# A change to a kernel

A Trainium2 kernel in raw Bass. Each change is traced through the code before it is run; then its result is given, and at the end why.

## The inputs

The reference program's inputs, by name, type and shape:

~~~text
L0_attn_x: float32 [32, 256, 128]
L0_attn_Wkqv: float32 [16, 128, 264]
L0_attn_bkqv: float32 [16, 264]
L0_attn_Wp: float32 [128, 128]
L0_attn_bp: float32 [128]
L0_ffn_gate_w: float32 [16, 128]
L0_ffn_e_bias: float32 [16]
L0_ffn_gate_proj: float32 [16, 64, 128]
L0_ffn_up_proj: float32 [16, 64, 128]
L0_ffn_down_proj: float32 [16, 128, 64]
L0_ffn_shared_gate_w: float32 [64, 128]
L0_ffn_shared_up_w: float32 [64, 128]
L0_ffn_shared_down_w: float32 [128, 64]
L1_attn_wq: float32 [128, 128]
L1_attn_wk: float32 [128, 128]
L1_attn_wv: float32 [128, 128]
L1_attn_wo: float32 [128, 128]
L1_ffn_w1: float32 [128, 512]
L1_ffn_b1: float32 [512]
L1_ffn_w2: float32 [512, 128]
L1_ffn_b2: float32 [128]
~~~

## The kernel

This version passes the check below. Parts that the changes do not touch are left out, as marked.

~~~python
from contextlib import ExitStack
import concourse.bass as bass
from concourse import mybir
ALU = mybir.AluOpType
ACT = mybir.ActivationFunctionType
F32 = mybir.dt.float32
BF16 = mybir.dt.bfloat16
F32R = mybir.dt.float32r
AX_X = mybir.AxisListType.X
P = 128
H = 16
DH = P // H
N = 256
TB = N // P
# ... lines 15 to 25 left out
CHUNK = 512
TC = CHUNK // P
# ... lines 28 to 35 left out
def after(engine, semaphore, count):
    if isinstance(count, int) and count <= 0:
        return
    engine.wait_ge(semaphore, count)
# ... lines 40 to 52 left out
def load_and_fold(nc, io, keep, tiles):
    with ExitStack() as stack:
# ... lines 55 to 72 left out
        bank = [m.ps(f"prep{i}", [P, 512]) for i in range(8)]
# ... lines 74 to 77 left out
        x_in = [m.sem(f"x_in{half}") for half in range(2)]
        ones_set, rounded = m.sem("ones_set"), m.sem("rounded")
        split, hi_done = m.sem("fold_split"), m.sem("weights_rounded")
# ... lines 81 to 124 left out
        with nc.Block() as block:
            @block.sync
            def _(sp):
                sp.dma_start(keep.ident, io["consts"][:, C_IDENT:C_IDENT + P]).then_inc(ident_in, 16)
# ... lines 129 to 215 left out
            def _(act):
# ... lines 217 to 220 left out
                for n, (kind, parts, cols, items, dst) in enumerate(jobs):
# ... lines 222 to 226 left out
                    if kind == ROUND:
                        src = src.rearrange("p (a b) -> p a b", a=dst[0].shape[1])
                        nc.scalar.copy(dst[0], src).then_inc(hi_done, 1)
# ... lines 230 to 234 left out
                    else:
                        src = src.rearrange("p (a b) -> p a b", a=dst.shape[1])
                        nc.scalar.copy(dst, src).then_inc(read_by_act, 1)
# ... lines 238 to 241 left out
            def _(dve):
# ... lines 243 to 255 left out
                for n, (kind, parts, cols, items, dst) in enumerate(jobs):
# ... lines 257 to 267 left out
                    if kind == ROUND:
                        hi, lo = dst
                        his += 1
                        dve.wait_ge(hi_done, his)
# ... lines 272 to 303 left out
def causal_attention(nc, keep, batches):
    pairs = batches // 2
    PT = 2 * TB
# ... lines 307 to 315 left out
    with ExitStack() as stack:
        m = Names(nc, stack)
        xh = m.sb("xh0", [P, PT, P])
        xTs = m.sb("xTs0", [P, W2])
# ... lines 320 to 338 left out
        o_ps = m.ps("o_ps0", [P, 512])
        misc = m.ps("misc0", [P, 512])
        set_up, cleared, stats_done = m.sem("set_up"), m.sem("cleared"), m.sem("stats_done1")
        v_cleared, var_done, mv_kept = m.sem("v_cleared0"), m.sem("var_done1"), m.sem("mv_kept1")
        xh_done, xh_turned, xTs_done = m.sem("xh_done"), m.sem("xh_turned"), m.sem("xTs_done")
# ... lines 344 to 348 left out
        o_copied, o_turned, rec_done, attn_done = m.sem("o_copied"), m.sem("o_turned"), m.sem("rec_done"), m.sem("attn_done")
        attn_turned, attnT_done, proj_ready, res_done = m.sem("attn_turned"), m.sem("attnT_done"), m.sem("proj_ready"), m.sem("res_done")
# ... lines 351 to 361 left out
        def pe_turn_x(pe, p):
            pe.wait_ge(xh_done, (p + 1) * PT)
            after(pe, res_done, p - 1)
            for t in range(PT):
                last = nc.tensor.transpose(misc[:, t * P:(t + 1) * P], xh[:, t, :], keep.ident)
            last.then_inc(xh_turned, 1)
# ... lines 368 to 424 left out
        def pe_turn_back(pe, p, t, makes):
            pe.wait_ge(o_copied, (p + 1) * GROUPS)
# ... lines 427 to 443 left out
        def act_xT(act, p):
            act.wait_ge(xh_turned, p + 1)
            after(act, v_ready, p)
            after(act, x_split, p)
            nc.scalar.copy(xTs[:, :], misc[:, :]).then_inc(xTs_done, 1)
# ... lines 449 to 453 left out
        def act_fold(act, p, h):
            act.wait_ge(g_ready, p * H + h + 1)
            after(act, g_split, p * H + h - 1)
            nc.scalar.copy(g_all[:, h % 2, :], g_ps[:, :]).then_inc(g_taken, 1)
        def act_exp(act, p, s):
# ... lines 459 to 461 left out
            for q in range(4 if kind == 0 else 2):
                at = slice(q, q + 1) if kind == 0 else slice(2 * q, 2 * q + 2)
# ... lines 464 to 467 left out
        def act_attnT(act, p):
            act.wait_ge(attn_turned, p + 1)
            after(act, proj_ready, p)
            nc.scalar.copy(attnT[:, :], misc[:, :]).then_inc(attnT_done, 1)
# ... lines 472 to 474 left out
        def pool_split_x(pool, p, i):
            pool.wait_ge(xTs_done, p + 1)
            after(pool, s_ready, (p - 1) * SLOTS)
            pool_round(x_hi[:, i, :], xTs[:, :]).then_inc(x_rounded, 1)
            pool.wait_ge(x_rounded, p + 1)
            pool.wait_ge(v_ready, p + 1)
            nc.gpsimd.tensor_tensor(x_lo[:, i, :], xTs[:, :], x_hi[:, i, :], ALU.subtract).then_inc(x_split, 1)
# ... lines 482 to 524 left out
        def dve_copy_o(dve, p, g):
            dve.wait_ge(pv_done, (p * GROUPS + g + 1) * 2)
            after(dve, o_turned, p * PT)
            nc.vector.tensor_copy(o[:, :, g, :], o_ps[:, :].rearrange("p (a n) -> p a n", a=2)).then_inc(o_copied, 1)
# ... lines 529 to 537 left out
        def dve_residual(dve, p):
# ... lines 539 to 541 left out
            nc.vector.tensor_tensor(xs, misc[:, :].rearrange("p (t d) -> p t d", t=PT), xs, ALU.add
                                    ).then_inc(res_done, 1)
# ... lines 544 to 562 left out
        END = pairs - 1
        with nc.Block() as block:
# ... lines 565 to 631 left out
            def _(pool):
                nc.gpsimd.memset(xh[:, :, P - 1:P], 1.0).then_inc(set_up, 1)
# ... lines 634 to 651 left out
            def _(dve):
# ... lines 653 to 655 left out
                def body(p, i, first, last):
                    for s in range(SLOTS):
                        if not first and s == PROJECT_AT + 1:
                            dve.wait_ge(res_done, p)
# ... lines 660 to 690 left out
                dve.wait_ge(res_done, pairs)
# ... lines 692 to 710 left out
def moe(nc, keep, tiles):
# ... lines 712 to 716 left out
    RING, LAG, PIECE, XRING = 3, 2, 2, 4
# ... lines 718 to 729 left out
    with ExitStack() as stack:
        m = Names(nc, stack)
        xh = m.sb("xh1", [P, 2, TC, P])
        xTs = m.sb("xTs1", [P, XRING, CHUNK])
# ... lines 734 to 763 left out
        misc = m.ps("misc1", [P, 512])
        y_ps = m.ps("y_ps", [P, 512])
        xh_done, xh_turned, xTs_done = m.sem("xh_done1"), m.sem("xh_turned1"), m.sem("xTs_done1")
# ... lines 767 to 773 left out
        down_done, res_done, stats_done = m.sem("down_done"), m.sem("res_done2"), m.sem("stats_done2")
        var_done, ahead_done = m.sem("var_done2"), m.sem("ahead_done")
        def pe_turn_x(pe, c):
            if c == 1:
                pe.wait_ge(ahead_done, TC)
            else:
                pe.wait_ge(xh_done, TC if c == 0 else c * TC)
                after(pe, l_copied, c)
            if c >= 4:
                pe.wait_ge(wT_done, c // 2)
            into = y_ps if c == 1 else misc
            for t in range(TC):
                last = nc.tensor.transpose(into[:, t * P:(t + 1) * P], xh[:, c % 2, t, :], keep.ident)
            last.then_inc(xh_turned, 1)
# ... lines 788 to 823 left out
        def act_xT(act, c):
            act.wait_ge(xh_turned, c + 1)
            after(act, x_split, c - XRING + 1)
            after(act, l_ready, c - XRING + 1)
            nc.scalar.copy(xTs[:, c % XRING, :], misc[:, :]).then_inc(xTs_done, 1)
        def act_logits(act, c):
            act.wait_ge(l_ready, c + 1)
            after(act, scored, c // 2 - 2)
            nc.scalar.copy(logits[:, c // 2 % 2, c % 2 * TC:(c % 2 + 1) * TC, :],
                           misc[:, 0:TC * E].rearrange("p (t e) -> p t e", t=TC)).then_inc(l_copied, 1)
# ... lines 834 to 841 left out
        def act_wT(act, r):
            act.wait_ge(w_turned, r + 1)
            after(act, w_written, 16 * r)
            nc.scalar.copy(wT[:, :], misc[0:2 * E, :]).then_inc(wT_done, 1)
        def act_round_x(act, c):
            wait_turned_copy(act, c)
            after(act, g_ready, (c - 1) * BLOCKS)
            nc.scalar.copy(x_hi[:, c % 2, :], xTs[:, c % XRING, :]).then_inc(x_rounded, 1)
        def pool_split_x(pool, c):
            pool.wait_ge(x_rounded, c + 1)
            nc.gpsimd.tensor_tensor(x_lo[:, c % 2, :], xTs[:, c % XRING, :], x_hi[:, c % 2, :], ALU.subtract
                                    ).then_inc(x_split, 1)
        def dve_route(dve, r, part):
# ... lines 855 to 868 left out
            if part == 0:
# ... lines 870 to 875 left out
                half = choice[:, :, :].rearrange("p t (q a) -> p (t q) a", a=2)
                hi2f = hi2[:, :, :, :].rearrange("p t g h -> p (t g h)")
                sum2f = sum2[:, :, :, :].rearrange("p t g h -> p (t g h)")
                v.tensor_tensor(hi2f, half[:, :, 0], half[:, :, 1], ALU.max)
                then(v.tensor_tensor(sum2f, half[:, :, 0], half[:, :, 1], ALU.add))
# ... lines 881 to 886 left out
            elif part < NG:
                group_ranks(part)
            elif part == 4:
# ... lines 890 to 895 left out
            elif part == 5:
# ... lines 897 to 899 left out
            elif part == 6:
# ... lines 901 to 906 left out
            elif part == 7:
# ... lines 908 to 910 left out
            else:
# ... lines 912 to 914 left out
                for i in range(2):
                    at = slice(i * TC, (i + 1) * TC)
                    last = v.scalar_tensor_tensor(out=weight[:, :, i, :], in0=test[:, at, :], scalar=SCALING,
                                                  in1=inv[:, at].unsqueeze(2).to_broadcast([P, TC, E]),
# ... lines 919 to 921 left out
        def dve_ahead(dve):
            for t in range(TC):
                n = TC + t
                nc.vector.tensor_scalar(xh[:, 1, t, :], keep.x[:, n, :], keep.rstd_col(n), keep.shift_col(n),
                                        ALU.mult, ALU.add).then_inc(ahead_done, 1)
            dve.wait_ge(xh_turned, 2)
            nc.vector.tensor_copy(xTs[:, 1, :], y_ps[:, :]).then_inc(ahead_done, 1)
        def dve_residual(dve, c):
            dve.wait_ge(down_done, (c + 1) * BLOCKS)
            xs = keep.x[:, c * TC:(c + 1) * TC, :]
            nc.vector.tensor_tensor(xs, y_ps[:, :].rearrange("p (t d) -> p t d", t=TC), xs, ALU.add).then_inc(res_done, 1)
        def dve_stats(dve, c):
            dve.wait_ge(res_done, c + 1)
# ... lines 935 to 940 left out
        with nc.Block() as block:
            @block.tensor
            def _(pe):
                for c in range(2):
                    pe_turn_x(pe, c)
                for c in range(2):
                    pe_logits(pe, c)
                for n in range(LAST):
# ... lines 949 to 960 left out
                    if n < 2:
                        pe_turn_x(pe, 2 + n)
# ... lines 963 to 967 left out
                    if n in turn_x_at:
                        pe_turn_x(pe, turn_x_at[n])
# ... lines 970 to 976 left out
            def _(act):
                act_norm(act, 0)
                act_xT(act, 0)
# ... lines 980 to 983 left out
                for c in (2, 3):
                    act_norm(act, c)
                    act_xT(act, c)
# ... lines 987 to 989 left out
                for n in range(LAST):
# ... lines 991 to 994 left out
                    if n - 1 in turn_x_at:
                        act_xT(act, turn_x_at[n - 1])
# ... lines 997 to 1075 left out
def hyperbolic_attention_and_mlp(nc, io, keep, y_dram, batches):
    GROUP = 4
    GROUPS = H // GROUP
    HP = H // 2
    PITCH = 64
    DROWS = 3 * DH + 4
    IROW, IROWS = 32, 6
    NORM_Q, NORM_K = 3 * DH, 3 * DH + 2
    W2 = 2 * N
    RING = 12
    TURN = 3
    PRODUCTS = (0, 1, 2, 3, 4, 5)
    SUMS_BEHIND = {5: (0, 2, 4)}
    ROWS_BY_SCALAR = (0, 3)
    EARLY_ROWS = 5
    VALUES_AT = (2, 3, 4, 5)
# ... lines 1092 to 1098 stand in the diff
        m = Names(nc, stack)
        xh = m.sb("xh3", [P, TB, P])
        xTs = m.sb("xTs3", [P, 2, N])
        sq = m.sb("sq", [P, TB, 2 * P])
        sides = m.sb("sides", [P, TB, 2, H])
        signs = m.sb("signs", [P, 2, TB, 2, H])
        rows = m.sb("rows", [P, 2, TB, H, PITCH], F32R)
        rowsT = m.sb("rowsT", [P, RING, 2, N], F32R)
        u = m.sb("u", [P, RING, 2 * W2])
        spare = m.sb("spare", [P, HP, 2 * W2])
        v = m.sb("v3", [P, TURN, TB, H, ROWS])
        o = m.sb("o3", [P, TURN, GROUPS, N])
        rec = m.sb("rec3", [P, TB, H])
        attn = m.sb("attn3", [P, TB, P])
        attnT = m.sb("attnT3", [P, N])
        part_stats = m.sb("part_stats3", [P, TURN, TB, 6])
        part_mv = m.sb("part_mv3", [P, TURN, TB, 2])
        eps = m.sb("eps4", [P, 1])
        std4 = m.sb("std4", [P, TURN, TB])
        rstd4 = m.sb("rstd4", [P, TURN, TB])
        xh4 = m.sb("xh4", [P, TURN, TB, P])
        hidden = m.sb("hidden", [P, WB, N])
# ... lines 1121 to 1128 left out
        o_ps = m.ps("o_ps3", [P, 512])
        r_ps = [m.ps(f"r_ps{n}", [P, 512]) for n in range(2)]
        misc = m.ps("misc3", [P, 512])
        spread = lambda at, n, form, **by: r_ps[1][:, at:at + n].rearrange(form, **by)
# ... lines 1133 to 1137 left out
        S_ = m.sem
        zeroed, v_cleared, stats_done = S_("zeroed"), S_("v_cleared"), S_("stats_done3")
        var_done = S_("var_done3")
        xh_done, xh_turned, xT_done, qkv_ready = S_("xh_done3"), S_("xh_turned3"), S_("xT_done3"), S_("qkv_ready")
        hi_done, qkv_taken = S_("hi_done"), S_("qkv_taken")
        norm2_done, gap_done = S_("norm2_done"), S_("gap_done")
        sides_done, inverse_done, masked_done, far_done = S_("sides_done"), S_("inverse_done"), S_("masked_done"), S_("far_done")
        inv_hi_done, rows_done, rows_turned, rowsT_done = S_("inv_hi_done"), S_("rows_done"), S_("rows_turned"), [S_(f"rowsT_done{n}") for n in range(2)]
        pair_ready, dist_done, u_done = S_("pair_ready"), S_("dist_done"), S_("u_done")
        raised = S_("raised")
        prod_done, root_done, ln_done, w_done, pv_done = S_("prod_done"), S_("root_done"), S_("ln_done"), S_("w_done"), S_("pv_done3")
        sum_landed = [S_(f"sum_landed{n}") for n in range(HP // 2)]
        o_copied, o_turned, rec_done, attn_done = S_("o_copied3"), S_("o_turned3"), S_("rec_done3"), S_("attn_done3")
        attn_turned, attnT_done, proj_ready, res_done = S_("attn_turned3"), S_("attnT_done3"), S_("proj_ready3"), S_("res_done3")
        weights_in, w1_ready, w1_folded, rows_set = S_("weights_in4"), S_("w1_ready"), S_("w1_folded"), S_("rows_set4")
        std4_done, rstd4_done, xh4_done, x4_turned = S_("std4_done"), S_("rstd4_done"), S_("xh4_done"), S_("x4_turned")
        late_xT4_done, h_ready, relu_done = S_("late_xT4_done"), S_("h_ready"), S_("relu_done")
        b2_added = S_("b2_added")
        y_ready, y_done, y_stored = S_("y_ready"), S_("y_done"), S_("y_stored")
        def wait_sum(engine, b, p):
            after(engine, sum_landed[p // 2], 16 * (b + 1))
        def slot(i, p):
            return (i * HP + p) % RING
        def next_pair(b, p, one_after):
            if p + 1 < HP:
                return b, p + 1
# ... lines 1164 to 1177 stand in the diff
                             stop=True).then_inc(qkv_ready, 1)
        def pe_turn_rows(pe, b, p):
            if p == 0:
                pe.wait_ge(rows_done, b + 1)
                after(pe, relu_done, 2 * (b - 4) - 1)
            after(pe, rowsT_done[p % 2], b * (HP // 2) + p // 2)
            for side in range(2):
                for j in range(TB):
                    at = (side * TB + j) * P
                    src = rows[:, side, j, 2 * p:2 * p + 2, :].rearrange("p h f -> p (h f)").bitcast(F32)
                    last = nc.tensor.transpose(r_ps[p % 2][:, at:at + P], src, keep.ident)
            last.then_inc(rows_turned, 1)
        def pe_pairs(pe, b, p, i):
            pe.wait_ge(rowsT_done[p % 2], b * (HP // 2) + p // 2 + 1)
            after(pe, dist_done, b * HP + p)
            after(pe, u_done, b * HP + p)
            for j in range(TB):
                for ps, r0, n in ((d_ps, 0, DROWS), (i_ps, IROW, IROWS)):
                    for e in range(2):
                        at = slice(e * PITCH + r0, e * PITCH + r0 + n)
                        last = nc.tensor.matmul(ps[:, e * W2 + j * N:e * W2 + (j + 1) * N],
                                                rowsT[at, slot(i, p), 1, j * P:(j + 1) * P],
                                                rowsT[at, slot(i, p), 0, :],
                                                start=True, stop=True)
            last.then_inc(pair_ready, 1)
        def pe_values(pe, b, g, i):
            pe.wait_ge(w_done, b * HP + 2 * g + 2)
            if g == 0:
                pe.wait_ge(qkv_taken, (b + 1) * TB)
            if g % 2 == 0:
                after(pe, o_copied, b * 2 + g // 2)
            if g == 0:
                after(pe, y_done, b - 3)
            for j in range(TB):
                for q in range(GROUP):
                    out = o_ps[q * ROWS:(q + 1) * ROWS, (g % 2) * N:(g % 2 + 1) * N]
                    at = q % 2 * W2 + j * N
                    last = nc.tensor.matmul(out, v[:, i, j, g * GROUP + q, :],
                                            u[:, slot(i, 2 * g + q // 2), at:at + N],
                                            start=(j == 0), stop=(j == TB - 1), skip_group_check=True)
            last.then_inc(pv_done, 1)
        def pe_turn_o(pe, b, j, i, users):
            pe.wait_ge(o_copied, (b + 1) * 2)
            pe.wait_ge(hi_done, users * TB)
            pe.wait_ge(qkv_taken, users * TB)
            after(pe, attn_done, b * TB + j)
            for g in range(GROUPS):
                last = nc.tensor.transpose(misc[:, g * P:(g + 1) * P], o[:, i, g, j * P:(j + 1) * P], keep.ident)
            last.then_inc(o_turned, 1)
        def pe_turn_attn(pe, b):
            pe.wait_ge(attn_done, (b + 1) * TB)
            for j in range(TB):
                last = nc.tensor.transpose(misc[:, j * P:(j + 1) * P], attn[:, j, :], keep.ident)
            last.then_inc(attn_turned, 1)
        def pe_project(pe, b):
            pe.wait_ge(attnT_done, b + 1)
            for j in range(TB):
                last = nc.tensor.matmul(misc[:, N + j * P:N + (j + 1) * P], attnT[:, j * P:(j + 1) * P],
                                        keep.qkvoT[:, 3, :], start=True, stop=True)
            last.then_inc(proj_ready, 1)
        def pe_keep_busy(count):
            for n in range(count):
                nc.tensor.matmul(o_ps[:, N:2 * N], keep.ident, keep.qkvoT[:, 0:2, :], start=True, stop=True,
# ... lines 1241 to 1246 stand in the diff
            pe.wait_ge(xh4_done, (b + 1) * TB)
            for j in range(TB):
# ... lines 1249 to 1256 stand in the diff
                w = half * HW + n
                last = nc.tensor.matmul(r_ps[half][:, n * N:(n + 1) * N], w1[:, w * P:(w + 1) * P], xTs[:, 1, :], start=True,
                                        stop=True)
            last.then_inc(h_ready, 1)
        def pe_y(pe, b, copies):
            pe.wait_ge(o_copied, copies)
            pe.wait_ge(relu_done, 2 * (b + 1))
            after(pe, y_done, b)
            for j in range(TB):
                out = o_ps[:, N + j * P:N + (j + 1) * P]
# ... lines 1267 to 1270 left out
        def act_norm(act, b):
            after(act, xh_turned, b)
            for j in range(TB):
                t = b * TB + j
                nc.scalar.activation(xh[:, j, :], keep.x[:, t, :], ACT.Identity, bias=keep.shift_col(t),
                                     scale=keep.rstd_col(t)).then_inc(xh_done, 1)
# ... lines 1277 to 1289 stand in the diff
            after(act, norm2_done, b)
            by_head = lambda n: misc[:, n * P:(n + 1) * P].rearrange("p (h e) -> p h e", h=H)
            twice = lambda n: by_head(n).unsqueeze(2).to_broadcast([P, H, 2, DH])
            first = rows[:, 0, j, :, 0:2 * DH].rearrange("p h (n e) -> p h n e", n=2)
            apart = rows[:, 1, j, :, 0:4 * DH].rearrange("p h (n e) -> p h n e", n=2)[:, :, :, 0:DH]
            nc.scalar.activation(first, twice(0), ACT.Copy, scale=-4.0)
            nc.scalar.activation(apart, twice(1), ACT.Copy)
            nc.scalar.activation(sq[:, j, :], misc[:, 0:2 * P], ACT.Square).then_inc(hi_done, 1)
        def copy_rows(engine, b, p, i):
            engine.wait_ge(rows_turned, b * HP + p + 1)
            after(engine, pair_ready, b * HP + p - RING + 1)
            dst = rowsT[:, slot(i, p), :, :].rearrange("p s n -> p (s n)")
            src = r_ps[p % 2][:, :]
            ins = nc.scalar.copy(dst, src) if engine is nc.scalar else nc.vector.tensor_copy(dst, src)
            ins.then_inc(rowsT_done[p % 2], 1)
        def act_roots(act, b, p, i):
# ... lines 1306 to 1309 left out
            else:
                act.wait_ge(u_done, b * HP + p + 1)
# ... lines 1312 to 1315 left out
        def act_weights(act, b, p, i, logarithm):
# ... lines 1317 to 1321 left out
            else:
                act.wait_ge(ln_done, b * HP + p + 1)
                nc.scalar.activation(pair, pair, ACT.Exp, scale=-1.0 if whole else -2.0).then_inc(w_done, 1)
        def act_attnT(act, b):
            act.wait_ge(attn_turned, b + 1)
            after(act, proj_ready, b)
            nc.scalar.copy(attnT[:, :], misc[:, 0:N]).then_inc(attnT_done, 1)
        def act_fold_w1(act):
            act.wait_ge(w1_ready, 1)
            act.wait_ge(rows_set, 2)
            nc.scalar.copy(w1[:, :], o_ps[:, :]).then_inc(w1_folded, 1)
        def act_std4(act, b, i):
            act.wait_ge(var_done, (b + 1) * TB)
            nc.scalar.activation(std4[:, i, :], part_mv[:, i, :, 1], ACT.Sqrt, bias=eps[:, 0:1]).then_inc(std4_done, 1)
        def act_late_xT4(act, b, at):
            act.wait_ge(x4_turned, b + 1)
            after(act, h_ready, 2 * b)
            nc.scalar.copy(xTs[:, 1, :], at).then_inc(late_xT4_done, 1)
        def act_relu(act, b, half):
            act.wait_ge(h_ready, 2 * b + half + 1)
            after(act, y_ready, b)
            dst = hidden[:, half * HW:(half + 1) * HW, :].rearrange("p w n -> p (w n)")
            nc.scalar.activation(dst, r_ps[half][:, :], ACT.Relu).then_inc(relu_done, 1)
        def pool_sum(pool, b, p, i):
            pool.wait_ge(root_done, b * HP + p + 2)
            at = slot(i, p)
            nc.gpsimd.dma_start(u[:, at:at + 2, :], spare[:, p:p + 2, :], accum_op=ALU.add).then_inc(sum_landed[p // 2], 16)
        def pool_product(pool, b, p, i):
            pool.wait_ge(u_done, b * HP + p + 1)
# ... lines 1351 to 1356 left out
        def pool_norm(pool, b):
            pool.wait_ge(xh_turned, b)
            for j in range(TB):
                t = b * TB + j
                nc.gpsimd.tensor_scalar(xh[:, j, :], keep.x[:, t, :], keep.rstd_col(t), keep.shift_col(t),
                                        ALU.mult, ALU.add).then_inc(xh_done, 1)
        def pool_norm4(pool, b, i):
            pool.wait_ge(rstd4_done, b + 1)
            after(pool, x4_turned, b - TURN + 1)
# ... lines 1366 to 1372 left out
        def dve_lo(dve, b, j, i):
            vec = nc.vector
            dve.wait_ge(hi_done, b * TB + j + 1)
            after(dve, pv_done, (b - TURN + 1) * GROUPS)
            by_head = lambda n: misc[:, n * P:(n + 1) * P].rearrange("p (h e) -> p h e", h=H)
# ... lines 1378 to 1380 left out
            vec.tensor_copy(v[:, i, j, :, 0:DH], by_head(2)).then_inc(qkv_taken, 1)
        def dve_features(dve, b):
            vec = nc.vector
            vec.tensor_reduce(r_ps[1][:, 0:64],
# ... lines 1385 to 1396 left out
            for side, at in ((0, NORM_Q), (1, NORM_K)):
                vec.scalar_tensor_tensor(out=rows[:, side, :, :, at + 1], in0=norm2[:, :, side, :], scalar=2.0,
                                         in1=rows[:, side, :, :, at], op0=ALU.mult, op1=ALU.subtract)
            dve.wait_ge(sides_done, 3 * (b + 1))
            vec.reciprocal(whole, sides[:, :, :, :]).then_inc(inverse_done, 1)
        def dve_features_end(dve, b):
# ... lines 1403 to 1411 left out
            at = lambda side, n: rows[:, side, :, :, IROW + n:IROW + n + 4:3]
            near = inverse[:, :, :, 0, :].rearrange("p a t h -> p t h a")
            there = far[:, :, :, :].rearrange("p a t h -> p t h a")
            vec.tensor_copy(at(0, 0), near)
            vec.tensor_copy(at(0, 1), near)
            dve.wait_ge(far_done, b + 1)
            vec.tensor_copy(at(1, 0), there)
            vec.tensor_copy(at(1, 2), there).then_inc(inv_hi_done, 1)
            dve.wait_ge(inv_hi_done, b + 1)
            vec.tensor_tensor(at(0, 2), near, at(0, 0), ALU.subtract)
            vec.tensor_tensor(at(1, 1), there, at(1, 0), ALU.subtract).then_inc(rows_done, 1)
        def dve_distances(dve, b, p, i):
            dve.wait_ge(pair_ready, b * HP + p + 1)
            after(dve, pv_done, b * GROUPS + p // 2 - RING // 2 + 1)
            nc.vector.tensor_scalar(u[:, slot(i, p), :], d_ps[:, :], 0.0, None, ALU.max).then_inc(dist_done, 1)
        def dve_ratio(dve, b, p, i):
            dve.wait_ge(dist_done, b * HP + p + 1)
            nc.vector.scalar_tensor_tensor(out=u[:, slot(i, p), :], in0=i_ps[:, :], scalar=1.0 / DEN_MIN,
                                           in1=u[:, slot(i, p), :], op0=ALU.min, op1=ALU.mult).then_inc(u_done, 1)
        def dve_copy_o(dve, b, n, i):
            dve.wait_ge(pv_done, b * GROUPS + 2 * n + 2)
            after(dve, o_turned, (b - TURN + 1) * TB)
            nc.vector.tensor_copy(o[:, i, 2 * n:2 * n + 2, :], o_ps[:, :].rearrange("p (g n) -> p g n", g=2)
                                  ).then_inc(o_copied, 1)
        def dve_normalise(dve, b, j):
            dve.wait_ge(o_turned, b * TB + j + 1)
            ov = misc[:, :].rearrange("p (h r) -> p h r", h=H)
# ... lines 1439 to 1444 left out
        def dve_residual(dve, b):
            dve.wait_ge(proj_ready, b + 1)
            xs = keep.x[:, bass.ds(b * TB, TB), :]
            nc.vector.tensor_tensor(xs, misc[:, N:2 * N].rearrange("p (t d) -> p t d", t=TB), xs, ALU.add
                                    ).then_inc(res_done, 1)
# ... lines 1450 to 1458 left out
        def dve_y(dve, b):
# ... lines 1460 to 1462 left out
            nc.vector.tensor_tensor(xs, o_ps[:, N:2 * N].rearrange("p (t d) -> p t d", t=TB), xs, ALU.add
                                    ).then_inc(y_done, 1)
        def over_batches(engine, body):
            def turn(r, some):
                for i in range(some):
                    b = TURN * r + i
# ... lines 1469 to 1472 left out
            whole = batches // TURN
            for r in range(2):
                turn(r, TURN)
            with engine.Fori(2, whole) as r:
                turn(r, TURN)
            turn(whole, batches % TURN)
        def written_out(body):
            for b in range(batches):
                body(b, b % TURN, b >= 1, b >= 2, b >= 3, b >= 4, b >= 5, b + 1 < batches, b + 2 < batches)
        END = batches - 1
        with nc.Block() as block:
            @block.tensor
            def _(pe):
                pe_turn_x(pe, 0)
                for j in range(TB):
                    pe_qkv(pe, 0, j)
                for p in range(EARLY_ROWS):
# ... lines 1490 to 1506 stand in the diff
                            pe_turn_rows(pe, b, r)
                        if four_before and p == HIDDEN_AT[1]:
                            pe_hidden(pe, b - 4, 1, (b + 1) * (HP // 2))
                        if one_before and p in VALUES_AT:
                            pe_keep_busy(BUSY_AHEAD.get(p, 0))
                            pe_values(pe, b - 1, VALUES_AT.index(p), (i - 1) % TURN)
                        if one_after:
# ... lines 1514 to 1517 left out
                        if two_before:
                            if BACK_AT <= p < BACK_AT + TB:
                                pe_turn_o(pe, b - 2, p - BACK_AT, (i - 2) % TURN, b + 2 if one_after else batches)
                            if p == ATTN_AT:
                                pe_turn_attn(pe, b - 2)
                            if p == PROJECT_AT:
                                pe_project(pe, b - 2)
# ... lines 1525 to 1539 stand in the diff
                def turn_o(b, j):
                    pe_turn_o(pe, b, j, b % TURN, batches)
                def hidden_of(b):
                    pe.wait_ge(late_xT4_done, b - END + 5)
                    for half in range(2):
                        pe_hidden(pe, b, half, batches * (HP // 2))
                def turn_x4(b):
                    after(pe, rowsT_done[0], batches * (HP // 2))
                    after(pe, relu_done, 2 * b)
                    pe_turn_x4(pe, b, b % TURN, r_ps[0], 0)
                copies = 2 * batches
                pe_y(pe, END - 4, copies - 2)
                for j in range(TB):
# ... lines 1553 to 1559 left out
                for g in range(GROUPS):
                    pe_values(pe, END, g, END % TURN)
                after(pe, res_done, END)
# ... lines 1563 to 1576 left out
            def _(act):
                act_norm(act, 0)
                act_xT(act, 0)
# ... lines 1580 to 1588 left out
                    if relu_of is not None:
                        act_relu(act, relu_of, 1)
                    for n in range(2):
                        act_weights(act, b, p + n, i, False)
                def body(b, i, one_before, two_before, three_before, four_before, five_before, one_after, two_after):
                    copy_rows(act, b, ROWS_BY_SCALAR[1], i)
                    if one_before:
                        nc.scalar.preload_act_table_set("natural_log_exp_and_others")
                    if one_after:
                        if four_before:
                            act_both_xT(act, b + 1, b - 4)
# ... lines 1600 to 1606 stand in the diff
                        if one_after and p in (0, 2):
                            act_hi(act, b + 1, p // 2)
                        if four_before and p == 2:
                            act_relu(act, b - 4, 0)
                    if three_before:
                        act_std4(act, b - 3, i)
                    for p in range(HP):
                        act_roots(act, b, p, i)
                        if two_before and p == 5:
                            act_attnT(act, b - 2)
                        if one_after and p == 4:
                            copy_rows(act, b + 1, ROWS_BY_SCALAR[0], (i + 1) % TURN)
                over_batches(act, body)
                nc.scalar.preload_act_table_set("natural_log_exp_and_others")
                act_late_xT4(act, END - 3, r_ps[0][:, 0:N])
                for p in range(0, HP, 2):
                    weights(END, END % TURN, p)
                    if p == 0:
                        for half in range(2):
                            act_relu(act, END - 3, half)
                        act_attnT(act, END - 1)
                nc.scalar.preload_act_table_set("sqrt_and_others")
                for b in (END - 2, END - 1):
                    act_std4(act, b, b % TURN)
                act_late_xT4(act, END - 2, r_ps[0][:, 0:N])
                act_attnT(act, END)
                for half in range(2):
                    act_relu(act, END - 2, half)
                act_late_xT4(act, END - 1, r_ps[0][:, 0:N])
                for half in range(2):
                    act_relu(act, END - 1, half)
                act_std4(act, END, END % TURN)
                act_late_xT4(act, END, r_ps[0][:, 0:N])
                for half in range(2):
                    act_relu(act, END, half)
            @block.gpsimd
            def _(pool):
                nc.gpsimd.memset(rows[:, :, :, :, :].bitcast(F32), 0.0).then_inc(v_cleared, 1)
                nc.gpsimd.memset(v[:, :, :, :, DH:ROWS], 0.0).then_inc(v_cleared, 1)
                pool.wait_ge(v_cleared, 2)
                nc.gpsimd.memset(rows[:, 0, :, :, NORM_K:NORM_K + 2].bitcast(F32), 1.0).then_inc(zeroed, 1)
# ... lines 1648 to 1652 left out
                def body(b, i, one_before, two_before, three_before, four_before, five_before, one_after, two_after):
                    for p in PRODUCTS:
                        pool_product(pool, b, p, i)
                        if p == 0 and one_before:
                            pool_sum(pool, b - 1, HP - 2, (i - 1) % TURN)
                        if p == NORM_BEHIND and two_after:
# ... lines 1659 to 1661 left out
                        if p == NORM4_BEHIND and three_before:
                            pool_norm4(pool, b - 3, i)
                written_out(body)
                pool_sum(pool, END, HP - 2, END % TURN)
                for b in (END - 2, END - 1, END):
                    pool_norm4(pool, b, b % TURN)
                for p in range(0, HP, 2):
                    wait_sum(pool, END, p)
            @block.vector
            def _(dve):
# ... lines 1672 to 1679 left out
                def body(b, i, one_before, two_before, three_before, four_before, five_before, one_after, two_after):
                    for p in range(HP):
                        if p == 3 and three_before:
                            dve.wait_ge(res_done, b - 2)
                        if p == 4 and three_before:
                            dve.wait_ge(stats_done, (b - 2) * TB)
                        dve_ratio(dve, b, p, i)
                        if p == 0 and three_before:
                            dve_residual(dve, b - 3)
                        for r in {0: (4,), 1: (5, 6), 2: (7,)}.get(p, ()):
                            copy_rows(dve, b, r, i)
                        if p == 2 and five_before:
                            dve_y(dve, b - 5)
                        if p == 3 and three_before:
                            dve_stats(b - 3, i)
                        if p == 4 and three_before:
                            dve_aggregate(b - 3, i)
                        if p == 6 and three_before:
                            dve_rstd4(dve, b - 3, i)
                        if one_before and p == 4:
                            dve_copy_o(dve, b - 1, 0, (i - 1) % TURN)
                        if one_after:
                            if p in (2, 4):
                                dve_lo(dve, b + 1, p // 2 - 1, (i + 1) % TURN)
                            if p == FEATURES_AT:
                                after(dve, relu_done, 2 * (b - 3))
# ... lines 1706 to 1709 left out
                        if one_before and p == 6:
                            dve_copy_o(dve, b - 1, 1, (i - 1) % TURN)
                        if one_after and p == 7:
                            for r in (1, 2):
                                copy_rows(dve, b + 1, r, (i + 1) % TURN)
                        following = next_pair(b, p, one_after)
                        if following:
                            dve_distances(dve, *following, i if p + 1 < HP else (i + 1) % TURN)
                over_batches(dve, body)
                last = lambda b: b % TURN
                def dve_moments(b):
                    dve.wait_ge(res_done, b + 1)
# ... lines 1722 to 1757 left out
class Kept:
    def __init__(self, m, tiles):
# ... lines 1760 to 1764 left out
        self.ident_f = m.sb("ident", [P, P])
        self.ident = self.ident_f[:, :]
        self.biases = m.sb("biases", [P, R_WIDTH])
        self.qkvoT = m.sb("qkvoT", [P, 4, P])
    def first_block(self, m):
        self.mask = m.sb("mask", [P, N])
# ... lines 1771 to 1785 left out
        keep = Kept(Names(nc, stack), tiles)
# ... lines 1787 to 1835 left out
~~~

## The check

Each version is built for the chip and then run in the instruction-level simulator with its race detector on. The run must end, and the outputs must be finite and agree with the reference within bounds. A version can fail by a data race, a semaphore race, a deadlock, NaN or inf, wrong values, a read of memory that it has not written, or a refusal by the build. The simulator fills memory that was never written with NaN and refuses most reads of bytes that still belong to an earlier tile.

## Change 1, to the kernel above

~~~diff
--- before.py
+++ after.py
@@ -1092,7 +1092,7 @@
     BACK_AT, ATTN_AT, PROJECT_AT = 4, 6, 7
     HIDDEN_AT = (1, 3)
     FEATURES_AT = 5
-    BUSY_AHEAD, BUSY_BEHIND = {5: 1}, {4: 4, 7: 1}
+    BUSY_AHEAD, BUSY_BEHIND = {5: 1}, {4: 4}
     HW = WB // 2
     NORM_BEHIND, NORM4_BEHIND = 2, 5
     with ExitStack() as stack:
@@ -1164,14 +1164,14 @@
             return (b + 1, 0) if one_after else None
         def pe_turn_x(pe, b):
             pe.wait_ge(xh_done, (b + 1) * TB)
-            after(pe, res_done, b - 3)
-            after(pe, hi_done, b * TB)
-            after(pe, qkv_taken, b * TB)
+            after(pe, xT_done, b)
             for j in range(TB):
-                last = nc.tensor.transpose(misc[:, j * P:(j + 1) * P], xh[:, j, :], keep.ident)
+                last = nc.tensor.transpose(o_ps[:, j * P:(j + 1) * P], xh[:, j, :], keep.ident)
             last.then_inc(xh_turned, 1)
         def pe_qkv(pe, b, j):
             pe.wait_ge(xT_done, b + 1)
+            if j == 0:
+                after(pe, res_done, b - 3)
             after(pe, hi_done, b * TB + j)
             after(pe, qkv_taken, b * TB + j)
             nc.tensor.matmul(misc[:, 0:3 * P], xTs[:, 0, j * P:(j + 1) * P], keep.qkvoT[:, 0:3, :], start=True,
@@ -1241,6 +1241,7 @@
                                  skip_group_check=True)
         def pe_fold_w1(pe):
             pe.wait_ge(weights_in, 16 * 5)
+            pe.wait_ge(xT_done, 1)
             nc.tensor.matmul(o_ps[:, :], zsum[:, :], w1_rows[:, :], start=True, stop=False)
             nc.tensor.matmul(o_ps[:, :], last_row[:, :], b1_row[:, :], start=False, stop=True).then_inc(w1_ready, 1)
         def pe_turn_x4(pe, b, i, to, into):
@@ -1249,8 +1250,6 @@
                 last = nc.tensor.transpose(to[:, into + j * P:into + (j + 1) * P], xh4[:, i, j, :], keep.ident)
             last.then_inc(x4_turned, 1)
         def pe_hidden(pe, b, half, rows_read):
-            if half == 0:
-                pe.wait_ge(w1_folded, 1)
             pe.wait_ge(rowsT_done[half], rows_read)
             after(pe, relu_done, 2 * b - 1 + half)
             for n in range(HW):
@@ -1277,13 +1276,13 @@
         def act_xT(act, b):
             act.wait_ge(xh_turned, b + 1)
             after(act, qkv_ready, b * TB)
-            nc.scalar.copy(xTs[:, 0, :], misc[:, 0:N]).then_inc(xT_done, 1)
+            nc.scalar.copy(xTs[:, 0, :], o_ps[:, 0:N]).then_inc(xT_done, 1)
         def act_both_xT(act, b, b4):
             act.wait_ge(xh_turned, b + 1)
             act.wait_ge(x4_turned, b4 + 1)
             after(act, qkv_ready, b * TB)
             after(act, h_ready, 2 * b4)
-            nc.scalar.copy(xTs[:, :, :].rearrange("p s n -> p (s n)"), misc[:, :]).then_inc(xT_done, 1)
+            nc.scalar.copy(xTs[:, :, :].rearrange("p s n -> p (s n)"), o_ps[:, :]).then_inc(xT_done, 1)
         def act_hi(act, b, j):
             act.wait_ge(qkv_ready, b * TB + j + 1)
             after(act, rows_turned, b * HP)
@@ -1490,17 +1489,13 @@
                     pe_turn_rows(pe, 0, p)
                 pe_pairs(pe, 0, 0, 0)
                 pe_fold_w1(pe)
+                pe.wait_ge(w1_folded, 1)
+                pe_turn_x(pe, 1)
                 def body(b, i, one_before, two_before, three_before, four_before, five_before, one_after, two_after):
                     for p in range(HP):
                         following = next_pair(b, p, one_after)
                         if following:
                             pe_pairs(pe, *following, i if p + 1 < HP else (i + 1) % TURN)
-                        if one_after and p == 0:
-                            pe_turn_x(pe, b + 1)
-                        if four_before and p == 0:
-                            if not one_after:
-                                pe.wait_ge(res_done, b - 2)
-                            pe_turn_x4(pe, b - 4, (i - 4) % TURN, misc, N)
                         if one_after and p == 1:
                             pe_qkv(pe, b + 1, 0)
                         for r in {0: (5, 6), 1: (7,)}.get(p, ()):
@@ -1525,15 +1520,22 @@
                         if one_after:
                             for r in {6: (1,), 7: (4,)}.get(p, ()):
                                 pe_turn_rows(pe, b + 1, r)
+                        if p == HP - 1 and one_after:
+                            if one_before:
+                                pe.wait_ge(o_copied, 2 * b)
+                            if two_after:
+                                pe_turn_x(pe, b + 2)
+                            if three_before:
+                                pe_turn_x4(pe, b - 3, i, o_ps, N)
                         if one_before:
-                            if p == HP - 1:
-                                pe.wait_ge(o_copied, 2 * b)
                             pe_keep_busy(BUSY_BEHIND.get(p, 0))
+                        if p == 0 and one_after:
+                            pe.wait_ge(xT_done, b + 2)
+                        if p == 0 and not one_after:
+                            pe.wait_ge(late_xT4_done, 1)
                         if five_before and p == 0:
                             pe_y(pe, b - 5, 2 * (b - 1))
                         if four_before and p == HIDDEN_AT[0]:
-                            if not one_after:
-                                pe.wait_ge(late_xT4_done, 1)
                             pe_hidden(pe, b - 4, 0, (b + 1) * (HP // 2))
                 over_batches(pe, body)
                 after(pe, res_done, END - 1)
@@ -1600,7 +1602,7 @@
                         else:
                             act_xT(act, b + 1)
                     elif four_before:
-                        act_late_xT4(act, b - 4, misc[:, N:2 * N])
+                        act_late_xT4(act, b - 4, o_ps[:, N:2 * N])
                     for p in range(0, HP, 2):
                         if one_before:
                             weights(b - 1, (i - 1) % TURN, p, b - 4 if four_before and p == 4 else None)
~~~

### Trace

1. Hunks in order.
 - `BUSY_BEHIND` loses key 7, so one dummy matmul into `o_ps[:, N:2N]` goes.
 - `pe_turn_x` writes `o_ps[:, 0:N]` instead of `misc`. Its waits on `res_done`, `hi_done` and `qkv_taken` go, and `after(pe, xT_done, b)` comes.
 - `pe_qkv` gains `res_done` at j == 0.
 - `pe_fold_w1` gains `xT_done >= 1`.
 - `pe_hidden` loses `w1_folded`.
 - `act_xT` and `act_both_xT` read `o_ps`.
 - The PE prologue gains the `w1_folded` wait and `pe_turn_x(pe, 1)`.
 - The turns of x and x4 move from body b, p = 0, to the end of the previous body. A wait on `xT_done` or `late_xT4_done` is added at p = 0.
 - ACT's late copy reads `o_ps[:, N:2N]`.

2. Dummy matmuls. Would one destroy the turned x? After the edit they run at p = 5 ahead of `pe_values` g = 3, and at p = 4 behind g = 2. The turns come at p = 7, and the next dummy is in the next body at p = 4. No printed dummy falls between turn and copy.

3. Prologue. `pe_turn_x(0)` writes o_ps and ACT copies it (`xT_done` = 1). `pe_fold_w1` overwrites the whole bank, now behind `pe.wait_ge(xT_done, 1)`. ACT reads it in `act_fold_w1`, and `pe.wait_ge(w1_folded, 1)` stands before `pe_turn_x(1)`. That wait also serves every later `pe_hidden`.
 Could it hang? The printed ACT body has no `act_fold_w1`, so the call lies in left-out lines ahead of `over_batches(act, body)`. PE has already issued the row turns, pairs (0,0) and the fold by then. `rows_set` has its setter in left-out lines.

4. Who makes xh for batch 1? `pool_norm(b)` waits `xh_turned >= b`, and `act_norm(b)` does the same, so batch 1 needs only turn 0 on either engine. Its call is not printed; the body's call carries `two_after`, which fits b+2, so batch 1 belongs before the body. Nothing printed ties it to body 0.

5. Indices. Body b, p = 7, turns x of b+2 under `two_after`, and x4 of b-3 under `three_before` and `one_after`. Body b+1 on ACT copies x of b+2, and x4 of (b+1)-4 = b-3 if b+1 >= 4, which is b >= 3. The conditions match.
 - b = 0: turn_x(2) only, copied by `act_xT` in body 1.
 - b = 3: turn_x(5) and x4 of 0; ACT body 4 runs `act_both_xT(5, 0)`.
 - b = END-1: no turn_x, x4 of END-4; body END's `act_late_xT4(END-4)` reads it.
 - `xh4` slot: (b-3) % 3 = i, as passed.

6. Earlier o_ps readers before the turns of body b. `dve_copy_o(b-1, 1)` is closed by `pe.wait_ge(o_copied, 2 * b)`; b = 0 has no earlier values. `dve_y(b-5)` reads `o_ps[:, N:2N]`; `pe_values(b-1, 0)` at p = 2 waited `y_done >= b-4`, exactly that one. The copy of x b+1 is closed by `after(pe, xT_done, b+2)`. Neither a bank conflict nor an overwrite remains.

7. Next o_ps writers. In body b+1, p = 0, `pe_y(b-4)` writes columns N:2N. Ahead of it stands `xT_done >= b+3`, the copy of x b+2, and `act_both_xT` takes both halves at once. In body END, `late_xT4_done >= 1` stands there instead. `pe_values` g = 0 comes later, at p = 2.
 `pe_hidden(b-4, 0)` at p = 1 needs `xTs[:, 1]`; the p = 0 waits cover it.

8. Waits removed for misc. `pe_qkv(b+1, 0)` is now the first writer. It has `res_done >= b-2` for `dve_residual(b-3)`, plus `hi_done` and `qkv_taken` at (b+1)*TB, the values the old turn used.
 Body END has no qkv and has lost `pe.wait_ge(res_done, b - 2)`. Its first misc writer is `pe_turn_o(END-2, 0)` at p = 4. Does it race `dve_residual(END-3)`, which reads `misc[:, N:2N]`? DVE at p = 3 does `dve.wait_ge(res_done, b - 2)` before its ratio. PE at p = 4 first runs `pe_pairs(END, 5)`, waiting `u_done >= 8*END+5`, the ratio of p = 4, issued after that DVE wait. The residual's completion semaphore is therefore in the chain, without leaning on queue order.

9. Deadlock at p = 7. PE waits for `xh4_done` of b-3. Pool reaches `pool_norm4(b-3)` behind product 5, and it needs `rstd4_done`. DVE gives that at p = 6 from `std4_done`, and ACT runs std4 before the roots of body b. ACT's preceding work needs PE only through early p of body b. If sums 0, 2, 4 precede norm4 on Pool, they need the root of p = 5. ACT then passes `copy_rows(b+1, 0)`, whose row turn comes before row 1 at PE p = 6. `pe_turn_rows(b+1, 4)` needs DVE's copy of row 2 at p = 7, which needs pairs (b,7), issued at PE p = 6. No cycle appears.
 xh of b+2: Pool norms it behind product 2 once `xh_turned >= b+2`, which turn_x(b+1) gave one body earlier.

10. Deadlock at p = 0. PE waits `xT_done >= b+2` after pairs (b,1) and row turns 5 and 6. ACT gets there after the roots of b-1 and `copy_rows(b, 3)`. Those need `u_done` of (b-1, 7), products, and row 3 turned. All come from PE work before this wait. Row turn 5 needs the copy of row 3, which ACT issues ahead of the x copy; row turn 6 needs row 4, copied by DVE at p = 0. `act_both_xT` also waits `qkv_ready >= (b+1)*TB` and `h_ready >= 2(b-4)`, both reached in body b-1. In END, `late_xT4_done` has the same shape.

11. `two_after` inside `Fori(2, whole)`. If the left-out lines 1469 to 1472 give constant True there, the last trip has b = 3*whole-1. b+2 < batches then needs batches % 3 = 2; a remainder of 1 would make PE wait for an xh never written. The call that passes the count is not printed; the inputs list has `L0_attn_x` as [32, 256, 128], so 32 batches. For scale, u (48 KiB), spare (32), rowsT (24), rows (16), v and o leave room for x of about 32 batches (32 KiB), and 32 % 3 = 2. This stays an unseen line and carries no verdict.

12. Operands. fp32 transposes into PSUM and ScalarE reads of PSUM are the same kinds as before. The Trainium skill's PSUM page says a second open accumulation group's `first_mm` in the same bank and quadrant spoils the first. Here, values groups finish at j = TB-1 and the transposes stand between complete groups. The epilogue's `late_xT4_done >= b - END + 5` count is unchanged, and `pe_y(END-4)` follows copies of END-1.

13. Weighing. No fault is found in the printed lines. The riskiest new access is the turned x and x4 parked in o_ps across the body boundary, closed by `pe.wait_ge(xT_done, b + 2)` before `pe_y`. Next is the dropped END wait, closed by the `u_done` chain of step 8. What remains is the unseen `two_after` flag and the prologue placement. The forecast is a pass.

Verdict before the run: it passes the check (chance of passing: 80 in 100).

### Result

The version passed the check. It also gave the right result on a Trainium2 chip.

## Why change 1 passed

A near version failed with a data race:

~~~text
PsumBankConflict: PSUM bank conflict (core 0): DVE READ(misc3) and the earlier Activation READ(misc3) both use PSUM bank 7, partitions 0-31, and nothing orders them: the earlier instruction is Activation instruction #1858 and engine DVE is only synchronized with Activation instructions through #1852.
Prior Instruction I-15154 : ACT TensorCopy wait:S[qkv_ready]>=8 out=[dt.float32@xTs3_set:[[512, 128], [1, 256]]] in=[dt.float32@misc3_set:[[512, 128], [1, 256]]]  update:S[xT_done3]++1
[cut]
~~~

From that version to this one (the hunks that bear on the fault; 8 others are left out):

~~~diff
--- before.py
+++ after.py
@@ -1165,8 +1165,7 @@
         def pe_turn_x(pe, b):
             pe.wait_ge(xh_done, (b + 1) * TB)
-            after(pe, hi_done, b * TB)
-            after(pe, qkv_taken, b * TB)
+            after(pe, xT_done, b)
             for j in range(TB):
-                last = nc.tensor.transpose(misc[:, j * P:(j + 1) * P], xh[:, j, :], keep.ident)
+                last = nc.tensor.transpose(o_ps[:, j * P:(j + 1) * P], xh[:, j, :], keep.ident)
             last.then_inc(xh_turned, 1)
         def pe_qkv(pe, b, j):
@@ -1280,5 +1277,11 @@
             act.wait_ge(xh_turned, b + 1)
             after(act, qkv_ready, b * TB)
-            nc.scalar.copy(xTs[:, 0, :], misc[:, 0:N]).then_inc(xT_done, 1)
+            nc.scalar.copy(xTs[:, 0, :], o_ps[:, 0:N]).then_inc(xT_done, 1)
+        def act_both_xT(act, b, b4):
+            act.wait_ge(xh_turned, b + 1)
+            act.wait_ge(x4_turned, b4 + 1)
+            after(act, qkv_ready, b * TB)
+            after(act, h_ready, 2 * b4)
+            nc.scalar.copy(xTs[:, :, :].rearrange("p s n -> p (s n)"), o_ps[:, :]).then_inc(xT_done, 1)
         def act_hi(act, b, j):
             act.wait_ge(qkv_ready, b * TB + j + 1)
@@ -1517,14 +1521,17 @@
                             for r in {6: (1,), 7: (4,)}.get(p, ()):
                                 pe_turn_rows(pe, b + 1, r)
-                        if p == HP - 1:
+                        if p == HP - 1 and one_after:
+                            if one_before:
+                                pe.wait_ge(o_copied, 2 * b)
                             if two_after:
                                 pe_turn_x(pe, b + 2)
-                            if three_before and one_after:
-                                pe.wait_ge(o_copied, 2 * b)
-                                pe_turn_x4(pe, b - 3, i, o_ps, 0)
+                            if three_before:
+                                pe_turn_x4(pe, b - 3, i, o_ps, N)
                         if one_before:
                             pe_keep_busy(BUSY_BEHIND.get(p, 0))
-                        if four_before and p == 0:
-                            pe.wait_ge(xT4_done, b - 3)
+                        if p == 0 and one_after:
+                            pe.wait_ge(xT_done, b + 2)
+                        if p == 0 and not one_after:
+                            pe.wait_ge(late_xT4_done, 1)
                         if five_before and p == 0:
                             pe_y(pe, b - 5, 2 * (b - 1))
@@ -1590,7 +1598,10 @@
                         nc.scalar.preload_act_table_set("natural_log_exp_and_others")
                     if one_after:
-                        act_xT(act, b + 1)
-                    if four_before:
-                        act_xT4(act, b - 4, o_ps[:, 0:N])
+                        if four_before:
+                            act_both_xT(act, b + 1, b - 4)
+                        else:
+                            act_xT(act, b + 1)
+                    elif four_before:
+                        act_late_xT4(act, b - 4, o_ps[:, N:2 * N])
                     for p in range(0, HP, 2):
                         if one_before:
@@ -1677,6 +1688,4 @@
                         dve_ratio(dve, b, p, i)
                         if p == 0 and three_before:
-                            if one_after:
-                                dve.wait_ge(xh_turned, b + 2)
                             dve_residual(dve, b - 3)
                         for r in {0: (4,), 1: (5, 6), 2: (7,)}.get(p, ()):
~~~

The risk is one PSUM bank with two readers. In the near version `act_xT` read `misc[:, 0:N]`. The ACT instruction in the message waits for `qkv_ready` >= 8, which with TB = 2 is `act_xT(4)` in body 3. The message does not name the DVE instruction. It is likely `dve_residual(0)` of the same body, which reads `misc[:, N:2 * N]`. Its `dve.wait_ge(xh_turned, b + 2)` orders DVE behind PE's turn, not behind ACT's copy of it. The columns are disjoint, but the bank and quadrant are the same. The Trainium skill's PSUM page and the message both make two unordered readers there a conflict.

Here `act_xT` and `act_both_xT` read `o_ps`, so that pair no longer shares a bank.

The same hazard could return in `o_ps`, with `dve_y` and `dve_copy_o`. Before the turns, `pe.wait_ge(o_copied, 2 * b)` and the `y_done` wait in `pe_values` retire the old DVE readers. After them, `pe.wait_ge(xT_done, b + 2)`, or `late_xT4_done` >= 1 in the last body, stands before `pe_y` and the values, so new DVE reads follow ACT's copy. In `misc`, `act_hi` follows `pe_qkv`, which waits for `res_done`.

The trace in hindsight. The forecast was right. Steps 6 and 7 decided it: they close both ends of the time in which turned x and x4 sit in `o_ps`, although they speak more of overwriting than of ACT and DVE reading together. Step 8 closes the `misc` side, the last body included. Steps 3, 4, 9 and 10 rested partly on left-out lines (the fold call on ACT, the norm of batch 1, row turns 0, 2 and 3). Step 11's 32 batches agrees with the inputs list, where `L0_attn_x` is [32, 256, 128]. The pass settles, for the batch count run, the `two_after` flag in the loop, the prologue placement and the absence of a deadlock; other counts were not run.

To carry over. When an intermediate moves to another PSUM bank, list every reader and writer of both banks by engine. Check that a wait covers completion of the copy out, since a wait on the producer does not order two readers of one bank and quadrant.
